# A change to a kernel

A Trainium2 kernel in raw Bass. Each change is traced through the code before it is run; then its result is given, and at the end why.

## The inputs

From the reference program:

~~~python
kernel_name = 'mk_gnn_ffn_d2_gnn_r8_e70db1'
~~~

The reference program's inputs, by name, type and shape:

~~~text
x: float32 [6250, 256]
src: int32 [206250]
dst: int32 [206250]
edge_type_500: int32 [206250]
L0_gnn_W1: float32 [256, 256]
L0_gnn_W2: float32 [256, 256]
L0_gnn_b: float32 [256]
L0_ffn_weight: float32 [256, 256]
L0_ffn_bias: float32 [256]
L1_gnn_relation_emb: float32 [500, 256]
L1_gnn_msg_w: float32 [4, 64, 64]
L1_gnn_msg_b: float32 [4, 64]
L1_gnn_upd_w: float32 [4, 64, 64]
L1_gnn_upd_b: float32 [4, 64]
L1_gnn_gate_w: float32 [1, 256]
L1_gnn_gate_b: float32 [1]
L1_ffn_attention_mask: float32 [8, 1, 1, 512]
L1_ffn_wr: float32 [256, 1]
L1_ffn_br: float32 [1]
L1_ffn_w1: float32 [256, 1024]
L1_ffn_b1: float32 [1024]
L1_ffn_w2: float32 [1024, 256]
L1_ffn_b2: float32 [256]
~~~

## The kernel

This version passes the check below. Parts that the changes do not touch are left out, as marked.

~~~python
import concourse.bass as bass
from concourse import mybir
from contextlib import ExitStack
F32 = mybir.dt.float32
BF16 = mybir.dt.bfloat16
F16 = mybir.dt.float16
I32 = mybir.dt.int32
ALU = mybir.AluOpType
ACT = mybir.ActivationFunctionType
AX = mybir.AxisListType.X
P = 128
N = 6250
D = 256
E = 206250
R = 500
H = 1024
NB = -(-N // P)
TAIL = N - (NB - 1) * P
W = 260
DW = D + 1
C = 35
WIN = C * P
SLOTS = NB * C
GRAN = 15
NP = 125
PER = E // NP
GROUPS = PER // GRAN
RG = 18
SG = 7
SPB = C // SG
EV = (C + 1) // 2
OD = C // 2
GR = 6
QG = EV // GR
RK = 4
RP = R // RK
EPB = 2 * QG
OPB = -(-OD // 2)
HT = H // P
HG = 30
HN = PER // HG
TC = -(-SLOTS // P)
TOP = N // 2 - 1
CB = -(-TOP // P)
CTAIL = TOP - (CB - 1) * P
FI = CB // 2 + 1
OUT_OF_REACH = 1 << 13
DIGITS = 10
TRIALS = 7
COUNTS = DIGITS + 3
EPS = 1e-5
UT = E // NP
SK = 3
U = 7
G = 8
class Chain:
    def __init__(self, eng, sem):
        self.eng, self.sem, self.base, self.n = eng, sem, 0, 0
    def __call__(self, ins):
        self.n += 1
        ins.then_inc(self.sem, 1)
        self.eng.wait_ge(self.sem, self.base + self.n)
    def enter(self, step, per):
        self.start, self.per = (self.base, self.n), per
        self.base, self.n = self.start[0] + self.start[1] + step * per, 0
    def leave(self, steps):
        assert self.n == self.per, (self.n, self.per)
        self.base, self.n = self.start[0] + self.start[1] + steps * self.per, 0
def program(nc, x, src, dst, etype, w1_0, w2_0, b_0, wf, bf, rel, msg_w, msg_b, upd_w, upd_b,
            gate_w, gate_b, wr, br, w1, b1, w2, b2, out):
    ctx = ExitStack()
    with ctx:
        def sb(name, shape, dt=F32):
            return ctx.enter_context(nc.sbuf_tensor(name, shape, dt))
        def sem(name):
            return ctx.enter_context(nc.semaphore(name))
        t1_d = nc.dram_tensor("t1_d", (NB * P, W), F32).ap()
        t2_d = nc.dram_tensor("t2_d", (NB * P, W), F32).ap()
        types_d = nc.dram_tensor("types_d", (SLOTS, P), F16).ap()
        rel_d = nc.dram_tensor("rel_d", (NB * QG, P, GR * DW), F32).ap()
        relw_d = nc.dram_tensor("relw_d", (R, DW), F32).ap()
        acc_d = nc.dram_tensor("acc_d", (NB * P, W), F32).ap()
        h_d = nc.dram_tensor("h_d", (NB * P, W), F32).ap()
        X = sb("X", [P, NB, D])
        accf = sb("accf", [P, NB * W])
        work = sb("work", [P, RG * W + 2 * GR * DW + GR * P + RK * GR * P])
        srci = sb("srci", [P, SLOTS], I32)
        dstf = sb("dstf", [P, SLOTS])
        both = sb("both", [P, 4 * 2 * D])
        sel = both[:, 0:2 * SG * P].rearrange("p (h j e) -> p h j e", h=2, e=P)
        zst = both[:, 0:4 * D].rearrange("p (r d) -> p r d", r=2)
        zts = both[:, 4 * D:8 * D].rearrange("p (r d) -> p r d", r=2)
        acc = accf[:, :].rearrange("p (b w) -> p b w", w=W)
        gath = work[:, 0:RG * W].rearrange("p (k w) -> p k w", w=W)
        o = RG * W
        relg = work[:, o:o + 2 * GR * DW].rearrange("p (h j w) -> p h j w", h=2, w=DW)
        types_h = work[:, o:o + TC * P // 2].bitcast(F16).rearrange("p (c e) -> p c e", e=P)
        o += 2 * GR * DW
        types_w = work[:, o:o + GR * P].bitcast(F16).rearrange("p (h n) -> p h n", h=2)
        types = types_w[:, :, :].rearrange("p h (j e) -> p h j e", e=P)
        o += GR * P
        oht = work[:, o:o + RK * GR * P].bitcast(BF16).rearrange("p (h t j e) -> p h t j e", h=2, t=RK, e=P)
        u_rows, u_rel, u_old = gath[0:NP, 0, :], gath[0:NP, 1, :], gath[0:NP, 2, :]
        u_edge = gath[0:NP, 3, :].bitcast(I32)[:, P:P + 3]
        u_dst = gath[0:NP, 3, :].bitcast(I32)[:, 0:NP]
        u_dstf, u_own = gath[0:NP, 4, 0:NP], gath[0:NP, 4, P:P + 1]
        src_n = work[0:NP, 0:PER].bitcast(I32)
        o = PER
        dst_n = work[0:NP, o:o + PER + 1].bitcast(I32)
        o += PER + 2
        hhi = work[0:NP, o:o + PER // 2].bitcast(BF16)
        o += PER // 2
        hlo = work[0:NP, o:o + PER // 2].bitcast(BF16)
        o += PER // 2
        ohlo = work[0:NP, o:o + HG * P].bitcast(BF16).rearrange("p (r l t) -> p r l t", r=2, l=P)
# ... lines 116 to 126 left out
        typf = accf[:, o + SLOTS:o + 2 * SLOTS]
        descent = dstf[0:NP, 0:PER]
        rel_sb = sel[:, :, :, :].rearrange("p h j e -> p (h j e)")[:, 0:RK * DW].rearrange("p (k w) -> p k w", w=DW)
        dsti = dstf[:, :].bitcast(I32)
        o = 2 * H
        f1 = work[:, 0:o].rearrange("p (t n) -> p t n", t=2)
        f2 = work[:, o:o + HT * D].rearrange("p (t n) -> p t n", t=HT)
        o += HT * D
        hid = work[:, o:o + 2 * HT * 2 * P].rearrange("p (r t n) -> p r t n", r=2, t=HT)
        o = 2 * H + HT * D
        place_lo = work[:, o:o + NB * P // 2].bitcast(BF16).rearrange("p (b l) -> p b l", l=P)
        o += NB * P // 2
        place_w = work[:, o:o + NB * CB].bitcast(BF16).rearrange("p (b q h) -> p b q h", q=2, h=CB)
        o += NB * CB
        place_hi = work[:, o:o + NB * CB // 2 + 1].bitcast(BF16)[:, 0:NB * CB].rearrange("p (b h) -> p b h", h=CB)
        hg = accf[:, 0:CB * W].rearrange("p (c w) -> p c w", w=W)
        base = X[:, 0:CB, :]
        relb = sb("relb", [P, 3, RK, DW + 1], BF16)
        tid = sb("tid", [P, RK])
        gw = sb("gw", [P, D])
        gprod = sb("gprod", [P, 2, D])
        gb = sb("gb", [P, 1])
        glog = sb("glog", [P, RK])
        ident = sb("ident", [P, P])
        ones = sb("ones", [P, P])
        iof = sb("iof", [P, P])
        iob = sb("iob", [P, P], BF16)
        zb = sb("zb", [P, P], BF16)
        w1s = sb("w1s", [P, 2, D])
        w2s = sb("w2s", [P, 2, D])
# ... lines 157 to 213 left out
        psE = ctx.enter_context(nc.psum_tensor("psE", [P, 4, 512], F32))
        psT = ctx.enter_context(nc.psum_tensor("psT", [P, 2, 512], F32))
        psY = ctx.enter_context(nc.psum_tensor("psY", [P, 2, 512], F32))
        psR = [psT[:, 0, :], psT[:, 1, :], psY[:, 0, :], psY[:, 1, :]]
# ... lines 218 to 255 left out
        s_pe = sem("s_pe")
# ... lines 257 to 303 left out
        s_rl = [sem(f"s_rl{h}") for h in range(2)]
# ... lines 305 to 311 left out
        def steps(eng, step):
            first = 3
            turns = (NB - first) // G
            for j in range(first):
                step(j, j % 2)
            with eng.Fori(0, turns) as i:
                for k in range(G):
                    step(first + G * i + k, (first + k) % 2)
            for j in range(first + G * turns, NB + 3):
                step(j, j % 2)
        def there(j):
            return not isinstance(j, int) or 0 <= j < NB
        block = ctx.enter_context(nc.Block())
        def loads(layer, b, k):
            r = k % RG
            per = 2 if r + RG < C else 1
            return (layer * NB + b) * per + k // RG + 1
        def group(layer, b, q):
            return (layer * NB + b) * QG + q
        def members(layer, q):
            return min(GR, (OD if layer else EV) - GR * q)
        def relations(layer, b, j):
            return layer * NB * EV + (OD if layer else EV) * b + j + 1
        half = RG // 2
        pairs = [list(range(j, min(j + 2, end))) for lo, end in ((0, half), (half, OD)) for j in range(lo, end, 2)]
        pair_of = {j: i for i, p in enumerate(pairs) for j in p}
        def bank(layer, b, j):
            return (j + j // half + 2 * (b % 2)) % 4 if layer else (EV * b + j) % 4
        @block.sync
        def _(sp):
# ... lines 342 to 345 left out
            sp.dma_start(dst_n[0:NP - 1, PER:PER + 1], dst.rearrange("(p e) -> p e", e=PER)[1:NP, 0:1],
                         allow_slow_non_contiguous=True).then_inc(s_dst, 16)
            sp.dma_start(rel_sb[0:RP, :, 0:D], rel.rearrange("(k p) d -> p k d", k=RK)).then_inc(s_gw, 16)
            sp.dma_start(gw[:, :], gate_w.broadcast_to([P, D])).then_inc(s_gw, 16)
            sp.dma_start(gb[:, :], gate_b.rearrange("(o d) -> o d", o=1).broadcast_to([P, 1])).then_inc(s_gw, 16)
            sp.dma_start(X[:, 0:NB - 1, :], x[0:(NB - 1) * P, :].rearrange("(b p) d -> p b d", p=P)).then_inc(s_x, 16)
            sp.dma_start(X[0:TAIL, NB - 1, :], x[(NB - 1) * P:N, :]).then_inc(s_x, 16)
            sp.wait_ge(s_relw, 1)
            sp.dma_start(relw_d.rearrange("(k p) d -> p k d", k=RK), rel_sb[0:RP, :, :]).then_inc(s_relwd, 16)
            sp.wait_ge(s_tp, 1)
            for c in range(NB // U):
# ... lines 357 to 367 left out
            def table(layer, dram):
                for c in range(NB // 7):
                    sp.wait_ge(s_trow, layer * NB + 7 * (c + 1))
                    sp.dma_start(dram.rearrange("(b p) w -> p b w", p=P)[:, 7 * c:7 * c + 7, :],
                                 acc[:, 7 * c:7 * c + 7, :]).then_inc(s_td, 16)
            def load_types(layer, b, q):
                g, n = group(layer, b, q), members(layer, q)
                row = layer * NB * EV + (OD if layer else EV) * b + GR * q
                if g >= 2:
                    sp.wait_ge(s_oht, g - 1)
                sp.dma_start(types_w[0:RP, g % 2, 0:n * P], types_d[row:row + n, :].rearrange(
                    "(o s) e -> o (s e)", o=1).broadcast_to([RP, n * P])).then_inc(s_tb[g % 2], 16)
            def store_rows(b, q):
                g = group(0, b, q)
                sp.wait_ge(s_relc, GR * (g + 1))
                sp.dma_start(rel_d[g, :, :], relg[:, g % 2, :, :].rearrange("p j w -> p (j w)")).then_inc(s_rst[g % 2], 16)
            def load_rows(b, q):
                g = group(0, b, q)
                if g >= 2:
                    sp.wait_ge(s_pe, 2 * (g - 1))
                sp.dma_start(relg[:, g % 2, :, :].rearrange("p j w -> p (j w)"), rel_d[g, :, :]).then_inc(s_rl[g % 2], 16)
            def unordered(layer):
                sp.load(any_drop, unsorted[0:1, 0:1])
                with sp.If_ne(any_drop, 0):
                    sp.wait_ge(s_uzero, layer + 1)
                    sp.dma_start(acc_d.rearrange("(b p) w -> p b w", p=P), acc[:, :, :]).then_inc(s_uacc, 16)
                    sp.wait_ge(s_uacc, 32 * layer + 16)
                    with sp.Fori(0, UT // SK) as i:
                        for k in range(SK):
                            e0 = (SK * i + k) * NP
                            for n, a in enumerate((src, dst, etype)):
                                sp.dma_start(u_edge[:, n:n + 1], a[bass.ds(e0, NP)].rearrange("(e o) -> e o", o=1),
                                             allow_slow_non_contiguous=True).then_inc(s_uload[k], 16)
                            sp.dma_start(u_dst, dst[bass.ds(e0, NP)].rearrange("(o e) -> o e", o=1).broadcast_to(
                                [NP, NP])).then_inc(s_uload[k], 16)
                            sp.wait_ge(s_uput[k], 16 * (layer * (UT // SK) + i) + 16)
                            sp.sem_inc(s_utile, 1)
                    sp.dma_start(acc[:, :, :], acc_d.rearrange("(b p) w -> p b w", p=P)).then_inc(s_uacc, 16)
                    sp.wait_ge(s_uacc, 32 * layer + 32)
# ... lines 407 to 419 left out
            load_types(1, 0, 1)
            sp.wait_ge(s_rst[0], 16 * (NB * QG - NB * QG // 2))
            sp.wait_ge(s_rst[1], 16 * (NB * QG // 2))
            load_rows(0, 0)
            load_rows(0, 1)
# ... lines 425 to 432 left out
            sp.wait_ge(s_mm, 2 * SLOTS)
            sp.wait_ge(s_oht, 2 * NB * QG)
            sp.dma_start(f1, w1.rearrange("(t p) n -> p t n", p=P)).then_inc(s_fw, 16)
            sp.dma_start(f2, w2.rearrange("(t p) n -> p t n", p=P)).then_inc(s_fw, 16)
# ... lines 437 to 443 left out
            sp.wait_ge(s_out, 16 * (NB // 7 + 1))
            sp.wait_ge(s_put, 16 * CB)
        @block.gpsimd
        def _(pool):
# ... lines 448 to 452 left out
            pool.memset(zb[:, :], 0.0).then_inc(s_const, 1)
            pool.iota(counted, [[1, P], [0, HG]], base=0, channel_multiplier=0, allow_small_or_imprecise_dtypes=True).then_inc(s_const, 1)
            pool.memset(tri[:, :], 1.0).then_inc(s_pool, 1)
            pool.iota(valid[:, :], [[P, NB]], base=0, channel_multiplier=1, allow_small_or_imprecise_dtypes=True).then_inc(s_const, 1)
            pool.iota(shift[:, :], [[-3, DIGITS]], base=3 * (DIGITS - 1), channel_multiplier=0).then_inc(s_const, 1)
            pool.iota(digit[:, :], [[1, TRIALS]], base=1, channel_multiplier=0).then_inc(s_const, 1)
            pool.iota(tid[:, :], [[RP, RK]], base=0, channel_multiplier=1, allow_small_or_imprecise_dtypes=True).then_inc(s_const, 1)
            pool.wait_ge(s_pool, 2)
            pool.affine_select(out=tri[:, :], in_=tri[:, :], compare_op=ALU.is_gt, fill=0.0, base=0,
# ... lines 462 to 464 left out
            def gathers(layer, table):
                for b in range(NB):
                    for k in range(C):
                        if k >= RG:
                            pool.wait_ge(s_mm, layer * SLOTS + C * b + k - RG + 1)
                        elif b > 0:
                            last = k + RG if k + RG < C else k
                            pool.wait_ge(s_mm, layer * SLOTS + C * (b - 1) + last + 1)
                        n = C * b + k
                        pool.indirect_dma_start(gath[:, k % RG, :], None, table, bass.IndirectOffsetOnAxis(
                            ap=srci[:, n:n + 1], axis=0)).then_inc(s_g[k % RG], 16)
            any_drop = pool.alloc_register("any_drop_pool")
            def unordered(layer, table):
                pool.load(any_drop, unsorted[0:1, 0:1])
                with pool.If_ne(any_drop, 0):
                    with pool.Fori(0, UT // SK) as i:
                        for k in range(SK):
                            n = layer * (UT // SK) + i
                            pool.wait_ge(s_uload[k], 64 * n + 64)
                            pool.sem_inc(s_turn, 1)
                            pool.wait_ge(s_td, 16 * (NB // 7) * (1 + layer))
                            pool.indirect_dma_start(u_rows, None, table, bass.IndirectOffsetOnAxis(
                                ap=u_edge[:, 0:1], axis=0)).then_inc(s_urows[k], 16)
                            if layer == 1:
                                pool.wait_ge(s_relwd, 16)
                                pool.indirect_dma_start(u_rel[:, 0:DW], None, relw_d, bass.IndirectOffsetOnAxis(
                                    ap=u_edge[:, 2:3], axis=0)).then_inc(s_urows[k], 16)
                            pool.wait_ge(s_uto, layer * UT + SK * i + k + 1)
                            pool.sem_inc(s_turn, 1)
                            pool.wait_ge(s_uacc, 32 * layer + 16)
                            pool.indirect_dma_start(u_old, None, acc_d, bass.IndirectOffsetOnAxis(
                                ap=u_edge[:, 1:2], axis=0)).then_inc(s_uold[k], 16)
                            pool.wait_ge(s_uadd, layer * UT + SK * i + k + 1)
                            pool.sem_inc(s_turn, 1)
                            pool.wait_ge(s_uacc, 32 * layer + 16)
                            pool.indirect_dma_start(acc_d, bass.IndirectOffsetOnAxis(ap=u_edge[:, 1:2], axis=0),
                                                    u_old, None).then_inc(s_uput[k], 16)
# ... lines 502 to 526 left out
            for k in range(4):
                pool.wait_ge(s_base[k], 16 * -(-(CB - k) // 4))
            for c in range(CB):
                rows = P if c < CB - 1 else CTAIL
                pool.wait_ge(s_fo, c + 3)
                pool.indirect_dma_start(out, bass.IndirectOffsetOnAxis(ap=picked[0:rows, c:c + 1], axis=0),
                                        base[0:rows, c, :], None).then_inc(s_put, 16)
        @block.tensor
        def _(pe):
# ... lines 536 to 543 left out
            pe.wait_ge(s_cnt, 1)
            nc.tensor.matmul(psY[:, 1, 0:NB + 2], ones[0:NP, :], cnt[0:NP, :], start=True, stop=True).then_inc(s_lo, 1)
            for n in range(HN):
                pe.wait_ge(s_oh, n + 1)
# ... lines 548 to 553 left out
            for c in range(TC):
# ... lines 555 to 557 left out
                pe.wait_ge(s_sc, c + 1)
                nc.tensor.transpose(psT[0:w, c % 2, 0:P], typf[:, P * c:P * c + w], ident[:, :]).then_inc(s_st, 1)
            pe.wait_ge(s_kneg, 1)
            for m in range(3):
# ... lines 562 to 566 left out
            def relation(layer, b, j):
                g = group(layer, b, j // GR)
                if j % GR == 0:
                    pe.wait_ge(s_oht, g + 1)
                if layer == 0:
                    if EV * b + j >= 4:
                        pe.wait_ge(s_relc, EV * b + j - 3)
                elif held[bank(1, b, j)]:
                    pe.wait_ge(s_po, held[bank(1, b, j)])
                if layer == 1:
                    held[bank(1, b, j)] = OPB * b + pair_of[j] + 1
                for t in range(RK):
                    for part in range(3):
                        ins = nc.tensor.matmul(psR[bank(layer, b, j)][:, 0:DW], oht[0:RP, g % 2, t, j % GR, :],
                                               relb[0:RP, part, t, 0:DW], start=(t == part == 0),
                                               stop=(t == RK - 1 and part == 2))
                ins.then_inc(s_rel, 1)
            def aggregate(layer, b, k):
                if k == 0 and b >= 2:
                    pe.wait_ge(s_ev, layer * NB + b - 1)
                if k % SG == 0:
                    pe.wait_ge(s_sel, (layer * NB + b) * SPB + k // SG + 1)
                if layer == 0:
                    pe.wait_ge(s_g[k % RG], 16 * loads(0, b, k))
                elif k % 2 == 0:
                    pe.wait_ge(s_pe, EPB * b + k // 6 + 1)
                else:
                    pe.wait_ge(s_po, OPB * b + pair_of[k // 2] + 1)
                half = ((layer * NB + b) * SPB + k // SG) % 2
                nc.tensor.matmul(psE[:, b % 2, 0:DW], sel[:, half, k % SG, :], gath[:, k % RG, 0:DW],
                                 start=(k == 0), stop=(k == C - 1)).then_inc(s_mm, 1)
            held = [0] * 4
            def edge_pass(layer):
                if layer == 1:
                    for j in range(3):
                        relation(1, 0, j)
                for b in range(NB):
                    for k in range(C):
                        if layer == 1 and k % 2:
                            j = k // 2 + 3
                            if j < OD:
                                relation(1, b, j)
                            elif b + 1 < NB:
                                relation(1, b + 1, j - OD)
                        aggregate(layer, b, k)
                        if layer == 0 and k % 2 == 0:
                            relation(0, b, k // 2)
            any_drop = pe.alloc_register("any_drop_pe")
            def unordered(layer):
                pe.load(any_drop, unsorted[0:1, 0:1])
                with pe.If_ne(any_drop, 0):
                    with pe.Fori(0, UT // SK) as i:
                        for k in range(SK):
                            n = layer * UT + SK * i + k
                            pe.wait_ge(s_usel, n + 1)
                            if layer == 0:
                                pe.wait_ge(s_urows[k], 16 * i + 16)
                            else:
                                pe.wait_ge(s_uprod, SK * i + k + 1)
                            nc.tensor.matmul(psE[0:NP, 0, 0:DW], sel[0:NP, 0, 0, 0:NP], u_rows[:, 0:DW],
                                             start=True, stop=True).then_inc(s_umm, 1)
            def dense(stage, nk, weights):
                first = stage * NB
                def turn(n, par, gap=1):
                    pe.wait_ge(s_z, n + 3)
                    pe.wait_ge(s_zts, n + gap)
                    for t in range(nk):
                        ins = nc.tensor.transpose(psT[:, par, t * P:t * P + P], zst[:, par, t * P:t * P + P], ident[:, :])
                    ins.then_inc(s_ztp, 1)
                def product(n, par, gap=1):
                    pe.wait_ge(s_zts, n + 3)
                    pe.wait_ge(s_yo, n + gap)
                    for t in range(nk):
                        ins = nc.tensor.matmul(psY[:, par, 0:D], zts[:, par, t * P:t * P + P], weights(t),
                                               start=(t == 0), stop=(t == nk - 1))
                    ins.then_inc(s_y, 1)
# ... lines 643 to 668 left out
            def turn_m(j, r, gap=1):
                pe.wait_ge(s_z, base_m + j + 3)
                pe.wait_ge(s_zts, base_m + j + gap)
                for t in range(2):
                    ins = nc.tensor.transpose(psT[:, r, t * P:t * P + P], zst[:, r, t * P:t * P + P], ident[:, :])
                ins.then_inc(s_ztp, 1)
            def messages_and_update(j, r):
                if there(j + 1):
                    turn_m(j + 1, 1 - r)
                if there(j):
                    pe.wait_ge(s_zts, base_m + j + 3)
                    pe.wait_ge(s_yo, base_m + j + (2 if isinstance(j, int) and j == 0 else 1))
                    for t in range(2):
                        ins = nc.tensor.matmul(psY[:, r, 0:D], zts[:, r, t * P:t * P + P], wt[:, 1, t, :],
# ... lines 683 to 700 left out
            with pe.Fori(0, COUNTS) as i:
                pe.wait_ge(s_hits, i + 1)
                nc.tensor.matmul(psE[:, 0, 0:TRIALS], ones[:, :], hits[:, :], start=True, stop=True).then_inc(s_total, 1)
            for n, marks in enumerate((tie, pick)):
                pe.wait_ge(s_hits, COUNTS + 1 + n)
                nc.tensor.matmul(psE[:, 1, 0:NB], tri[:, :], marks[:, :], start=True, stop=True)
                nc.tensor.matmul(psE[:, 2, 0:NB], ones[:, :], marks[:, :], start=True, stop=True).then_inc(s_total, 1)
            pe.wait_ge(s_place, 1)
            for b in range(NB):
# ... lines 710 to 713 left out
            def turn(m, par, blocks=2):
                pe.wait_ge(s_fz, m + 3)
                pe.wait_ge(s_fts, m + 1)
                for t in range(2):
                    for q in range(blocks):
                        ins = nc.tensor.transpose(psT[:, par, (2 * t + q) * P:(2 * t + q) * P + P],
                                                  zst[:, par, q * D + t * P:q * D + t * P + P], ident[:, :])
                ins.then_inc(s_ftp, 1)
            def feed(m, par, blocks=2):
                w = blocks * P
                pe.wait_ge(s_fts, m + 3)
                for ht in range(HT):
                    pe.wait_ge(s_hs, HT * m + ht + 1)
                    for t in range(2):
                        ins = nc.tensor.matmul(psE[:, ht % 4, 0:w], f1[:, t, ht * P:ht * P + P],
                                               zts[:, par, 2 * t * P:2 * t * P + w], start=(t == 0), stop=(t == 1))
                    ins.then_inc(s_hp, 1)
                for q in range(blocks):
                    pe.wait_ge(s_fc, 2 * m + q + 1)
                    for ht in range(HT):
                        pe.wait_ge(s_hs, HT * m + ht + 5)
                        ins = nc.tensor.matmul(psY[:, q, 0:D], hid[:, par, ht, q * P:q * P + P], f2[:, ht, :],
                                               start=(ht == 0), stop=(ht == HT - 1))
# ... lines 737 to 750 left out
        def _(act):
# ... lines 752 to 773 left out
            act.wait_ge(s_sq, 1)
            nc.scalar.activation(glog[0:RP, :], glog[0:RP, :], ACT.Sigmoid, bias=gb[0:RP, :]).then_inc(s_sqd, 1)
            act.wait_ge(s_sq, 2)
            nc.scalar.activation(degu[:, :], degu[:, :], ACT.Sqrt).then_inc(s_sqd, 1)
# ... lines 778 to 785 left out
            def block_out(layer, b):
                act.wait_ge(s_mm, layer * SLOTS + C * b + C)
                nc.scalar.copy(acc[:, b, 0:DW], psE[:, b % 2, 0:DW]).then_inc(s_ev, 1)
            def edge_pass(layer):
                act.wait_ge(s_td, (layer + 1) * 16 * (NB // 7))
                for b in range(NB):
                    for j in range(EV if layer == 0 else 0):
                        g = group(0, b, j // GR)
                        act.wait_ge(s_rel, relations(0, b, j))
                        if j % GR == 0 and g >= 2:
                            act.wait_ge(s_rst[g % 2], 16 * (g // 2))
                        nc.scalar.copy(relg[:, g % 2, j % GR, :], psR[bank(0, b, j)][:, 0:DW]).then_inc(s_relc, 1)
                        if j == 2 and b > 0:
                            block_out(0, b - 1)
                    if layer == 1:
                        block_out(1, b)
                if layer == 0:
                    block_out(0, NB - 1)
            def squares(b):
                act.wait_ge(s_ssq, b + 1)
                act.wait_ge(s_emb, b + 1)
                nc.scalar.activation(sqj[:, :], acc[:, b, 0:D], ACT.Square,
                                     accum_out=ssq[:, bass.ds(b, 1)]).then_inc(s_ssq, 1)
            def dense(stage, nk):
                def copy(n, par, gap=1):
                    act.wait_ge(s_ztp, n + 3)
                    act.wait_ge(s_y, n + gap)
                    nc.scalar.copy(zts[:, par, 0:nk * P], psT[:, par, 0:nk * P]).then_inc(s_zts, 1)
# ... lines 814 to 840 left out
            def rows_m(j, r):
                act.wait_ge(s_ztp, base_m + j + 1)
                nc.scalar.copy(zst[:, r, 0:D], acc[:, j, 0:D]).then_inc(s_z, 1)
            def turned_m(j, r, gap=1):
                act.wait_ge(s_ztp, base_m + j + 3)
                act.wait_ge(s_y, base_m + j + gap)
                nc.scalar.copy(zts[:, r, 0:D], psT[:, r, 0:D]).then_inc(s_zts, 1)
            def messages_and_update(j, r):
                if there(j + 2):
                    rows_m(j + 2, r)
                if there(j + 1):
                    turned_m(j + 1, 1 - r)
                if there(j - 1):
                    act.wait_ge(s_uztp, j + 2)
                    act.wait_ge(s_uy, j)
                    nc.scalar.copy(zts[:, 1 - r, D:2 * D], psE[:, 1 - r, 0:D]).then_inc(s_uzts, 1)
# ... lines 857 to 863 left out
            def feed(m, par, blocks=2):
                w = blocks * P
                for ht in range(HT):
                    act.wait_ge(s_hp, HT * m + ht + 1)
                    nc.scalar.activation(hid[:, par, ht, 0:w], psE[:, ht % 4, 0:w], ACT.Gelu_apprx_tanh,
                                         bias=b1s[:, ht:ht + 1]).then_inc(s_hs, 1)
# ... lines 870 to 874 left out
        def _(dve):
            v = nc.vector
            link = Chain(dve, s_dve)
            roots = [0]
            def root(t, ahead):
                roots[0] += 1
                ahead.then_inc(s_sq, 1)
                dve.wait_ge(s_sqd, roots[0])
                link(v.reciprocal(t, t))
            dve.sem_inc(s_z, 2)
            dve.sem_inc(s_uz, 2)
            dve.sem_inc(s_uyo, 2)
            dve.sem_inc(s_yo, 2)
            dve.sem_inc(s_fz, 2)
            dve.sem_inc(s_fts, 2)
            dve.sem_inc(s_fo, 2)
            dve.sem_inc(s_fc, 2)
            v.memset(X[:, NB - 1, :], 0.0)
            v.memset(dst_n[:, PER:PER + 1], 1 << 13).then_inc(s_pad, 1)
            def moments():
                link(v.tensor_tensor(sm0[:, :], st[:, :, 1], st[:, :, 4], ALU.add))
                link(v.tensor_scalar(mean[:, :], sm0[:, :], 0.5, None, ALU.mult))
                link(v.tensor_tensor(sm0[:, :], st[:, :, 1], st[:, :, 4], ALU.subtract))
                link(v.tensor_tensor(sm0[:, :], sm0[:, :], sm0[:, :], ALU.mult))
                link(v.tensor_tensor(sm1[:, :], st[:, :, 2], st[:, :, 5], ALU.add))
                link(v.tensor_scalar(sm1[:, :], sm1[:, :], 1.0 / D, EPS, ALU.mult, ALU.add))
                root(rstd[:, :], v.scalar_tensor_tensor(rstd[:, :], sm0[:, :], 0.25, sm1[:, :], ALU.mult, ALU.add))
            def normed(out, b):
                return v.tensor_scalar(out, X[:, b, :], mean[:, bass.ds(b, 1)], rstd[:, bass.ds(b, 1)],
                                       ALU.subtract, ALU.mult)
            dve.wait_ge(s_const, 12)
            link(v.tensor_scalar(starts[:, 0:NB], iof[:, 0:NB], float(P), None, ALU.mult))
# ... lines 907 to 944 left out
            for n in range(HN):
                if n >= 2:
                    dve.wait_ge(s_hmm, n - 1)
                for one_hot, bits, wide in ((ohlo, hlo, P), (ohhi, hhi, NB)):
                    ins = v.tensor_tensor(one_hot[:, n % 2, :, :],
                                          bits[:, HG * n:HG * n + HG].unsqueeze(1).broadcast_to([NP, wide, HG]),
                                          counted[:, 0:wide, :], ALU.is_equal)
                ins.then_inc(s_oh, 1)
            dve.wait_ge(s_edst, 16 * NB)
            v.tensor_tensor(dstf[:, :].rearrange("p (b k) -> p b k", k=C), dsti.rearrange("p (b k) -> p b k", k=C),
                            b128[:, :].unsqueeze(2).broadcast_to([P, NB, C]), ALU.subtract)
            dve.wait_ge(s_etyp, 16 * NB)
            t_in = typi.rearrange("p (b k) -> p b k", k=C)
            v.tensor_copy(typf[:, 0:NB * EV].rearrange("p (b j) -> p b j", j=EV), t_in[:, :, 0:C:2])
            v.tensor_copy(typf[:, NB * EV:SLOTS].rearrange("p (b j) -> p b j", j=OD), t_in[:, :, 1:C:2]).then_inc(s_cv, 1)
            dve.wait_ge(s_relwd, 16)
            for part in range(3):
                link(v.tensor_copy(relb[0:q, part, :, 0:DW], rel_sb[0:q, :, :]))
                if part < 2:
                    link(v.tensor_tensor(rel_sb[0:q, :, :], rel_sb[0:q, :, :], relb[0:q, part, :, 0:DW], ALU.subtract))
            dve.wait_ge(s_hist, 1)
            root(degu[:, :], v.tensor_scalar(degu[:, :], psY[:, 0, 0:NB], 1.0, None, ALU.max))
            dve.wait_ge(s_w, 16 * (3 + 32 + 8))
            for m in (1, 2):
                for bo, bi in ((0, 3), (1, 2), (2, 3)):
                    p0 = 64 * (bo % 2)
                    a = wraw[p0:p0 + 64, m, bo // 2, 64 * bi:64 * bi + 64]
                    ins = v.tensor_scalar(a, a, -1.0, None, ALU.mult)
            ins.then_inc(s_kneg, 1)
            dve.wait_ge(s_x, 32)
            with dve.Fori(0, NB // U) as i:
                for k in range(U):
# ... lines 977 to 986 left out
            for b in range(NB):
                v.tensor_scalar(acc[:, b, 0:D], X[:, b, :], mean[:, b:b + 1], rdeg[:, b:b + 1],
                                ALU.subtract, ALU.mult).then_inc(s_trow, 1)
            def pick_edges(layer, b, g):
                n = (layer * NB + b) * SPB + g
                if n >= 2:
                    dve.wait_ge(s_mm, SG * (n - 1))
                k = C * b + SG * g
                v.tensor_tensor(sel[:, n % 2, :, :], iof[:, :].unsqueeze(1).broadcast_to([P, SG, P]),
                                dstf[:, k:k + SG].unsqueeze(2).broadcast_to([P, SG, P]), ALU.is_equal).then_inc(s_sel, 1)
            def one_hots(layer, b, q):
                g, n = group(layer, b, q), members(layer, q)
                dve.wait_ge(s_tb[g % 2], 16 * (g // 2 + 1))
                if g >= 2:
                    before = g - 2
                    lb, bb, qb = before // (NB * QG), before % (NB * QG) // QG, before % QG
                    dve.wait_ge(s_rel, relations(lb, bb, GR * qb + members(lb, qb) - 1))
                for t in range(RK):
                    ins = v.tensor_scalar(oht[0:RP, g % 2, t, 0:n, :], types[0:RP, g % 2, 0:n, :], tid[0:RP, t:t + 1],
                                          None, ALU.is_equal)
                ins.then_inc(s_oht, 1)
            def even_products(b, e):
                g = group(0, b, e // 2)
                for i in range(3):
                    k = 6 * e + 2 * i
                    dve.wait_ge(s_g[k % RG], 16 * loads(1, b, k))
                if e % 2 == 0:
                    dve.wait_ge(s_rl[g % 2], 16 * (g // 2 + 1))
                r = 6 * e % RG
                rows = gath[:, r:r + 5:2, 0:DW]
                j = 3 * (e % 2)
                v.tensor_tensor(rows, rows, relg[:, g % 2, j:j + 3, :], ALU.mult).then_inc(s_pe, 1)
            def odd_products(b, o):
                j, n = pairs[o][0], len(pairs[o])
                dve.wait_ge(s_rel, relations(1, b, j + n - 1))
                for i in range(n):
                    k = 2 * (j + i) + 1
                    dve.wait_ge(s_g[k % RG], 16 * loads(1, b, k))
                first = bank(1, b, j)
                pair = (psT if first < 2 else psY)[:, first % 2:first % 2 + n, 0:DW]
                k0 = (2 * j + 1) % RG
                rows = gath[:, k0:k0 + 2 * n - 1:2, 0:DW]
                v.tensor_tensor(rows, rows, pair, ALU.mult).then_inc(s_po, 1)
            def edge_pass(layer):
                pick_edges(layer, 0, 0)
                one_hots(layer, 0, 0)
                if layer == 1:
                    even_products(0, 0)
                    odd_products(0, 0)
                for b in range(NB):
                    for k in range(C):
                        ahead, slot = (b, k + 5) if k + 5 < C else (b + 1, k + 5 - C)
                        if ahead < NB and slot % SG == 0:
                            pick_edges(layer, ahead, slot // SG)
                        ahead, slot = (b, k + 9) if k + 9 < C else (b + 1, k + 9 - C)
                        if ahead < NB and slot % 12 == 0 and slot // 12 < QG:
                            one_hots(layer, ahead, slot // 12)
                        if layer == 1:
                            ahead, slot = (b, k + 2) if k + 2 < C else (b + 1, k + 2 - C)
                            if ahead < NB and slot % 6 == 0:
                                even_products(ahead, slot // 6)
                            ahead, slot = (b, k + 2) if k + 2 < C else (b + 1, k + 2 - C)
                            if ahead < NB and slot % 2 and slot // 2 == pairs[pair_of[slot // 2]][0]:
                                odd_products(ahead, pair_of[slot // 2])
            any_drop = dve.alloc_register("any_drop_dve")
            def unordered(layer):
                dve.load(any_drop, unsorted[0:1, 0:1])
                with dve.If_ne(any_drop, 0):
                    v.memset(accf[:, :], 0.0).then_inc(s_uzero, 1)
                    with dve.Fori(0, UT // SK) as i:
                        for k in range(SK):
                            n = layer * UT + SK * i + k
                            dve.wait_ge(s_uload[k], 64 * (layer * (UT // SK) + i) + 64)
                            v.tensor_copy(u_dstf, u_dst)
                            v.tensor_copy(u_own, u_edge[:, 1:2]).then_inc(s_uown, 1)
                            dve.wait_ge(s_uown, n + 1)
                            dve.sem_inc(s_uto, 1)
                            v.tensor_scalar(sel[0:NP, 0, 0, 0:NP], u_dstf, u_own, None, ALU.is_equal).then_inc(s_usel, 1)
                            if layer == 1:
                                dve.wait_ge(s_urows[k], 16 * (UT // SK) + 32 * i + 32)
                                v.tensor_tensor(u_rows[:, 0:DW], u_rows[:, 0:DW], u_rel[:, 0:DW],
                                                ALU.mult).then_inc(s_uprod, 1)
                            dve.wait_ge(s_uold[k], 16 * (layer * (UT // SK) + i) + 16)
                            dve.wait_ge(s_umm, n + 1)
                            v.tensor_tensor(u_old[:, 0:DW], u_old[:, 0:DW], psE[0:NP, 0, 0:DW], ALU.add).then_inc(s_uadd, 1)
                    dve.wait_ge(s_uacc, 32 * layer + 32)
            edge_pass(0)
# ... lines 1074 to 1076 left out
            root(inq[:, :], v.tensor_scalar(inq[:, :], acc[:, :, D], 1.0, None, ALU.max))
            def sweep(stage, rows, step, after=None):
                dve.wait_ge(s_ztp, stage * NB + 2)
                rows(0, 0)
# ... lines 1081 to 1092 left out
            def freed(stage, j):
                dve.wait_ge(s_ztp, stage * NB + j + 1)
            def product(stage, j):
                dve.wait_ge(s_y, stage * NB + j + 3)
            def taken(stage, j):
                dve.wait_ge(s_yo, stage * NB + j + 3)
            def settle():
                link(v.memset(glog[:, 0:1], 0.0))
            def rows0(j, r):
                deg_j = degu[:, bass.ds(j, 1)]
                v.scalar_tensor_tensor(zst[:, r, 0:D], acc[:, j, 0:D], deg_j, tmp[:, r, :], ALU.mult, ALU.add)
                v.scalar_tensor_tensor(zst[:, r, D:2 * D], acc[:, j, 0:D], deg_j, tmp[:, r, :],
                                       ALU.mult, ALU.mult).then_inc(s_z, 1)
            def step0(j, r, first=False, left=G):
                if left > 1:
                    freed(0, j + 2)
                    rows0(j + 2, r)
                if left > 2:
                    normed(tmp[:, 1 - r, :], j + 3)
                product(0, j)
                v.scalar_tensor_tensor(gprod[:, r, :], psY[:, r, 0:D], has[:, bass.ds(j, 1)], b0s[:, :],
                                       ALU.mult, ALU.add).then_inc(s_yo, 1)
                taken(0, j)
                v.scalar_tensor_tensor(acc[:, j, 0:D], gprod[:, r, :], 0.01, gprod[:, r, :],
                                       ALU.mult, ALU.max).then_inc(s_emb, 1)
# ... lines 1118 to 1140 left out
            def rows1(j, r):
                normed(zst[:, r, 0:D], j).then_inc(s_z, 1)
            def moments_of(j):
                v.bn_stats(st[:, j, :], X[:, j, :])
            def step1(j, r, first=False, left=G):
                if left > 1:
                    freed(1, j + 2)
                    rows1(j + 2, r)
                product(1, j)
                v.tensor_tensor(gprod[:, r, :], psY[:, r, 0:D], bfs[:, :], ALU.add).then_inc(s_yo, 1)
                taken(1, j)
                v.tensor_tensor(X[:, j, :], X[:, j, :], gprod[:, r, :], ALU.add)
                if not first:
                    moments_of(j - 1)
# ... lines 1155 to 1161 left out
            for b in range(NB):
                v.tensor_scalar(acc[:, b, 0:D], X[:, b, :], mean[:, b:b + 1], rdeg[:, b:b + 1],
                                ALU.subtract, ALU.mult).then_inc(s_trow, 1)
            edge_pass(1)
            dve.wait_ge(s_ev, 2 * NB)
# ... lines 1167 to 1273 left out
            link(v.tensor_scalar(sm0[:, 0:CB], psE[:, 3, CB:2 * CB], float(P), None, ALU.mult))
            v.tensor_tensor(picked[:, :], sm0[:, 0:CB], psE[:, 3, 0:CB], ALU.add).then_inc(s_picked, 1)
            def rows(m, r, i, blocks=2):
                for q in range(blocks):
                    dve.wait_ge(s_h[2 * r + q], 16 * i + 16)
                dve.wait_ge(s_ftp, m + 1)
                v.tensor_copy(zst[:, r, 0:blocks * D].rearrange("p (q d) -> p q d", d=D),
                              hg[:, bass.ds(2 * m, blocks), 0:D]).then_inc(s_fz, 1)
            def turned(m, r, blocks=2):
                dve.wait_ge(s_ftp, m + 3)
                dve.wait_ge(s_fy, 2 * m + 1)
                w = blocks * P
                v.tensor_copy(zts[:, r, :].rearrange("p (t n) -> p t n", t=2)[:, :, 0:w],
                              psT[:, r, :].rearrange("p (t n) -> p t n", t=2)[:, :, 0:w]).then_inc(s_fts, 1)
            def finish(m, r, i, blocks=2):
                for q in range(blocks):
                    dve.wait_ge(s_base[2 * r + q], 16 * i + 16)
                    dve.wait_ge(s_fy, 2 * m + q + 3)
                    v.tensor_tensor(gprod[:, q, :], psY[:, q, 0:D], b2s[:, :], ALU.add).then_inc(s_fc, 1)
                    c = 2 * m + q
                    dve.wait_ge(s_fc, c + 3)
                    v.scalar_tensor_tensor(base[:, c, :], gprod[:, q, :], hg[:, c, D:DW], base[:, c, :],
                                           ALU.mult, ALU.add).then_inc(s_fo, 1)
                dve.wait_ge(s_fo, 2 * m + blocks + 2)
# ... lines 1298 to 1313 left out
_INS = ['x', 'src', 'dst', 'edge_type_500', 'L0_gnn_W1', 'L0_gnn_W2', 'L0_gnn_b', 'L0_ffn_weight', 'L0_ffn_bias',
        'L1_gnn_relation_emb', 'L1_gnn_msg_w', 'L1_gnn_msg_b', 'L1_gnn_upd_w', 'L1_gnn_upd_b', 'L1_gnn_gate_w',
        'L1_gnn_gate_b', 'L1_ffn_wr', 'L1_ffn_br', 'L1_ffn_w1', 'L1_ffn_b1', 'L1_ffn_w2', 'L1_ffn_b2']
def kernel(**inputs):
# ... lines 1318 to 1322 left out
    for name in _INS:
        a = _np.ascontiguousarray(inputs[name])
        arrays[f"in_{name}"] = a
        args.append(nc.dram_tensor(f"in_{name}", a.shape, mybir.dt.from_np(a.dtype), kind="ExternalInput").ap())
    args.append(nc.dram_tensor("out_0", (N, D), F32, kind="ExternalOutput").ap())
# ... lines 1328 to 1331 left out
~~~

## The check

Each version is built for the chip and then run in the instruction-level simulator with its race detector on. The run must end, and the outputs must be finite and agree with the reference within bounds. A version can fail by a data race, a semaphore race, a deadlock, NaN or inf, wrong values, a read of memory that it has not written, or a refusal by the build. The simulator fills memory that was never written with NaN and refuses most reads of bytes that still belong to an earlier tile.

## Change 1, to the kernel above

~~~diff
--- before.py
+++ after.py
@@ -5,6 +5,7 @@
 BF16 = mybir.dt.bfloat16
 F16 = mybir.dt.float16
 I32 = mybir.dt.int32
+F32R = mybir.dt.float32r
 ALU = mybir.AluOpType
 ACT = mybir.ActivationFunctionType
 AX = mybir.AxisListType.X
@@ -30,14 +31,14 @@
 SPB = C // SG
 EV = (C + 1) // 2
 OD = C // 2
-GR = 6
+GR = 3
 QG = EV // GR
 RK = 4
 RP = R // RK
-EPB = 2 * QG
+EPB = QG
 OPB = -(-OD // 2)
 HT = H // P
-HG = 30
+HG = 15
 HN = PER // HG
 TC = -(-SLOTS // P)
 TOP = N // 2 - 1
@@ -83,7 +84,8 @@
         h_d = nc.dram_tensor("h_d", (NB * P, W), F32).ap()
         X = sb("X", [P, NB, D])
         accf = sb("accf", [P, NB * W])
-        work = sb("work", [P, RG * W + 2 * GR * DW + GR * P + RK * GR * P])
+        work = sb("work", [P, 2 * H + HT * D + 2 * HT * 2 * P])
+        oht = sb("oht", [P, 2, RK, GR, P], F32R)
         srci = sb("srci", [P, SLOTS], I32)
         dstf = sb("dstf", [P, SLOTS])
         both = sb("both", [P, 4 * 2 * D])
@@ -98,8 +100,6 @@
         o += 2 * GR * DW
         types_w = work[:, o:o + GR * P].bitcast(F16).rearrange("p (h n) -> p h n", h=2)
         types = types_w[:, :, :].rearrange("p h (j e) -> p h j e", e=P)
-        o += GR * P
-        oht = work[:, o:o + RK * GR * P].bitcast(BF16).rearrange("p (h t j e) -> p h t j e", h=2, t=RK, e=P)
         u_rows, u_rel, u_old = gath[0:NP, 0, :], gath[0:NP, 1, :], gath[0:NP, 2, :]
         u_edge = gath[0:NP, 3, :].bitcast(I32)[:, P:P + 3]
         u_dst = gath[0:NP, 3, :].bitcast(I32)[:, 0:NP]
@@ -136,12 +136,11 @@
         o = 2 * H + HT * D
         place_lo = work[:, o:o + NB * P // 2].bitcast(BF16).rearrange("p (b l) -> p b l", l=P)
         o += NB * P // 2
-        place_w = work[:, o:o + NB * CB].bitcast(BF16).rearrange("p (b q h) -> p b q h", q=2, h=CB)
-        o += NB * CB
-        place_hi = work[:, o:o + NB * CB // 2 + 1].bitcast(BF16)[:, 0:NB * CB].rearrange("p (b h) -> p b h", h=CB)
+        place_w = dstf[:, 0:NB * CB].bitcast(BF16).rearrange("p (b q h) -> p b q h", q=2, h=CB)
+        place_hi = srci[:, 0:NB * CB // 2 + 1].bitcast(BF16)[:, 0:NB * CB].rearrange("p (b h) -> p b h", h=CB)
         hg = accf[:, 0:CB * W].rearrange("p (c w) -> p c w", w=W)
         base = X[:, 0:CB, :]
-        relb = sb("relb", [P, 3, RK, DW + 1], BF16)
+        relb = sb("relb", [P, 2, RK, DW + 1], F32R)
         tid = sb("tid", [P, RK])
         gw = sb("gw", [P, D])
         gprod = sb("gprod", [P, 2, D])
@@ -384,7 +383,7 @@
             def load_rows(b, q):
                 g = group(0, b, q)
                 if g >= 2:
-                    sp.wait_ge(s_pe, 2 * (g - 1))
+                    sp.wait_ge(s_pe, g - 1)
                 sp.dma_start(relg[:, g % 2, :, :].rearrange("p j w -> p (j w)"), rel_d[g, :, :]).then_inc(s_rl[g % 2], 16)
             def unordered(layer):
                 sp.load(any_drop, unsorted[0:1, 0:1])
@@ -576,10 +575,10 @@
                 if layer == 1:
                     held[bank(1, b, j)] = OPB * b + pair_of[j] + 1
                 for t in range(RK):
-                    for part in range(3):
-                        ins = nc.tensor.matmul(psR[bank(layer, b, j)][:, 0:DW], oht[0:RP, g % 2, t, j % GR, :],
-                                               relb[0:RP, part, t, 0:DW], start=(t == part == 0),
-                                               stop=(t == RK - 1 and part == 2))
+                    for part in range(2):
+                        ins = nc.tensor.matmul(psR[bank(layer, b, j)][:, 0:DW + 1], oht[0:RP, g % 2, t, j % GR, :],
+                                               relb[0:RP, part, t, :], start=(t == part == 0),
+                                               stop=(t == RK - 1 and part == 1))
                 ins.then_inc(s_rel, 1)
             def aggregate(layer, b, k):
                 if k == 0 and b >= 2:
@@ -589,7 +588,7 @@
                 if layer == 0:
                     pe.wait_ge(s_g[k % RG], 16 * loads(0, b, k))
                 elif k % 2 == 0:
-                    pe.wait_ge(s_pe, EPB * b + k // 6 + 1)
+                    pe.wait_ge(s_pe, EPB * b + k // (2 * GR) + 1)
                 else:
                     pe.wait_ge(s_po, OPB * b + pair_of[k // 2] + 1)
                 half = ((layer * NB + b) * SPB + k // SG) % 2
@@ -890,6 +889,7 @@
             dve.sem_inc(s_fo, 2)
             dve.sem_inc(s_fc, 2)
             v.memset(X[:, NB - 1, :], 0.0)
+            v.memset(relb[:, :, :, :].bitcast(F32), 0.0)
             v.memset(dst_n[:, PER:PER + 1], 1 << 13).then_inc(s_pad, 1)
             def moments():
                 link(v.tensor_tensor(sm0[:, :], st[:, :, 1], st[:, :, 4], ALU.add))
@@ -958,10 +958,9 @@
             v.tensor_copy(typf[:, 0:NB * EV].rearrange("p (b j) -> p b j", j=EV), t_in[:, :, 0:C:2])
             v.tensor_copy(typf[:, NB * EV:SLOTS].rearrange("p (b j) -> p b j", j=OD), t_in[:, :, 1:C:2]).then_inc(s_cv, 1)
             dve.wait_ge(s_relwd, 16)
-            for part in range(3):
-                link(v.tensor_copy(relb[0:q, part, :, 0:DW], rel_sb[0:q, :, :]))
-                if part < 2:
-                    link(v.tensor_tensor(rel_sb[0:q, :, :], rel_sb[0:q, :, :], relb[0:q, part, :, 0:DW], ALU.subtract))
+            link(v.tensor_copy(relb[0:q, 0, :, 0:DW], rel_sb[0:q, :, :]))
+            link(v.tensor_tensor(rel_sb[0:q, :, :], rel_sb[0:q, :, :], relb[0:q, 0, :, 0:DW].bitcast(F32), ALU.subtract))
+            link(v.tensor_copy(relb[0:q, 1, :, 0:DW], rel_sb[0:q, :, :]))
             dve.wait_ge(s_hist, 1)
             root(degu[:, :], v.tensor_scalar(degu[:, :], psY[:, 0, 0:NB], 1.0, None, ALU.max))
             dve.wait_ge(s_w, 16 * (3 + 32 + 8))
@@ -1006,16 +1005,14 @@
                                           None, ALU.is_equal)
                 ins.then_inc(s_oht, 1)
             def even_products(b, e):
-                g = group(0, b, e // 2)
-                for i in range(3):
+                g = group(0, b, e)
+                for i in range(GR):
                     k = 6 * e + 2 * i
                     dve.wait_ge(s_g[k % RG], 16 * loads(1, b, k))
-                if e % 2 == 0:
-                    dve.wait_ge(s_rl[g % 2], 16 * (g // 2 + 1))
+                dve.wait_ge(s_rl[g % 2], 16 * (g // 2 + 1))
                 r = 6 * e % RG
                 rows = gath[:, r:r + 5:2, 0:DW]
-                j = 3 * (e % 2)
-                v.tensor_tensor(rows, rows, relg[:, g % 2, j:j + 3, :], ALU.mult).then_inc(s_pe, 1)
+                v.tensor_tensor(rows, rows, relg[:, g % 2, :, :], ALU.mult).then_inc(s_pe, 1)
             def odd_products(b, o):
                 j, n = pairs[o][0], len(pairs[o])
                 dve.wait_ge(s_rel, relations(1, b, j + n - 1))
@@ -1030,6 +1027,7 @@
             def edge_pass(layer):
                 pick_edges(layer, 0, 0)
                 one_hots(layer, 0, 0)
+                one_hots(layer, 0, 1)
                 if layer == 1:
                     even_products(0, 0)
                     odd_products(0, 0)
@@ -1039,8 +1037,8 @@
                         if ahead < NB and slot % SG == 0:
                             pick_edges(layer, ahead, slot // SG)
                         ahead, slot = (b, k + 9) if k + 9 < C else (b + 1, k + 9 - C)
-                        if ahead < NB and slot % 12 == 0 and slot // 12 < QG:
-                            one_hots(layer, ahead, slot // 12)
+                        if ahead < NB and slot % 6 == 0 and slot // 6 < QG:
+                            one_hots(layer, ahead, slot // 6)
                         if layer == 1:
                             ahead, slot = (b, k + 2) if k + 2 < C else (b + 1, k + 2 - C)
                             if ahead < NB and slot % 6 == 0:
~~~

### Trace

1. Hunks in order.
 - `F32R` is added.
 - GR goes 6 to 3, so QG = 18/3 = 6; EPB = QG = 6; HG goes 30 to 15, so HN = 110.
 - `work` shrinks; `oht` becomes its own F32R tensor.
 - `place_w` moves to `dstf`, `place_hi` to `srci`.
 - `relb` becomes two F32R parts of width 258.
 - `load_rows` waits on `s_pe` g-1.
 - Relation matmuls use two parts over 258 columns in the `psR` banks.
 - `aggregate` divides by 2*GR.
 - A memset of `relb` is added, and its fill is rewritten.
 - `even_products` handles one group per call.
 - `one_hots` gets a second prologue call and stride 6.

2. Size of `work`. The new width is 2048 + 2048 + 4096 = 8192 words. `hid` starts at 4096 and ends at 8192, exactly. `gath` ends at 4680, `relg` takes 2·3·257 = 1542 and ends at 6222, and `types_w` ends at 6606. `types_h` is 14·64 = 896 words, 4680 to 5576. In the count phase `hlo` ends at 4952 and `ohlo` takes 15·128 = 1920, ending at 6872. `ohhi` is defined in left-out lines; two halves of 49·15 bf16 would be 735 words, ending at 7607. `place_lo` ends at 4096 + 3136 = 7232. All printed views fit.

3. SBUF growth. `work` loses 3412 words (13648 B), `oht` adds 3072 words (12288 B), and `relb` goes from 6192 B to 8256 B. The net is +704 B. Allocations are partly left out, so the total cannot be formed; the growth is small.

4. Do the moved place buffers trample live data? `place_w` needs 49·25 = 1225 words of 1715 in `dstf`; `place_hi` needs 613 of 1715 in `srci`. The last reader of `dstf` is `pick_edges`, on the same Vector queue. The last readers of `srci` are the layer 1 gathers. Vector passes `dve.wait_ge(s_ev, 2 * NB)`; ScalarE raises that after `s_mm` reaches its end, and each of those matmuls follows a product whose Vector instruction waited on `s_g`. So gathers have completed. The writes of the place buffers are in left-out lines, but they belong to the later selection phase. `unordered` touches neither buffer. Closed for the printed lines.

5. Are the F32R operands legal and written? Both matmul operands are F32R, and the output is fp32 in one bank: 258 of 512 columns. `oht` is written by `tensor_scalar` under its F32R name. `relb` columns 0 to 256 are written by `tensor_copy` under F32R. Column 257 is written only by `v.memset(relb[:, :, :, :].bitcast(F32), 0.0)`, a zero, exact in any rounding. Whether the builder objects to an fp32 producer of that column is something the Trainium skill does not say; this stays a residual risk of H. The vector engine page gives a strict FIFO with 4-byte output; Vector passes `link` waits between the memset and the later copies, and PE waits on `s_oht`, incremented much later by Vector.

6. Is the split right? Part 0 is the rounded copy, the subtraction reads it back through `bitcast(F32)`, and part 1 copies the remainder. Each step is under `link`, so each read follows a completed write, as the vector page's read-after-write warning demands. A one-hot row selects hi + lo over t = 0..3. `start` is set only at t = part = 0 and `stop` at t = 3, part = 1, so the bank group is opened once. Consumers read 0:DW, and column 257 sums zeros.

7. Does the schedule of `one_hots` cover every group? Prologue: q = 0, 1. In block 0, slot = k + 9 hits 12, 18, 24, 30 at k = 3, 9, 15, 21: q = 2 to 5. Then k = 26 gives the next block's q = 0 and k = 32 its q = 1. Later blocks repeat this. No group is missed or doubled: `s_oht` ends at 588 = 2·49·6, which SP awaits.

8. Layer 0 deadlock? q = 2 at k = 3 waits for `s_rel` 3. PE gives that after aggregate 4, needing only selection group 0. q = 3 at k = 9 waits for relation 5 after aggregate 10; selection 1 was issued at k = 2. Relation 3 needs `s_oht` 2, from the prologue. q = 4 at k = 15 waits for relation 8 after aggregate 16; selection 2 issued at k = 9. q = 5 at k = 21 waits for relation 11 after aggregate 22; selection 3 at k = 16. At k = 26 the wait is for relation 14, aggregate 28; selection 4 at k = 23. At k = 32 it is relation 17, aggregate 34. Each is satisfiable.

9. Layer 1 deadlock? PE runs relations three ahead. Relation 3 at k = 1 needs group 1, which is exactly the new prologue call. That call waits for the last layer 0 group's relations, complete by then, and for `load_types(1, 0, 1)`, issued before SP's row loads. q = 3 at k = 9 waits for relation 5, issued at PE k = 5 after aggregates 0 to 4, covered by the prologue products. q = 4 waits for relation 8 at PE k = 11; its bank 0 is freed by pair 2, made at Vector k = 7. q = 5 waits for relation 11 at PE k = 17; bank 0 is freed by pair 4 at k = 15. The next q = 1 at k = 32 waits for the last group of two members, relation 16, at PE k = 27; pair 11,12 is made at k = 21 and even product 4 at k = 22. Satisfiable.

10. Even products. e = 0..5 pairs with group 6b + e; k = 6e, 6e+2, 6e+4 reaches 34, inside C. Three gathered rows match three `relg` rows. `s_pe` rises six per block, matching `EPB * b + k // 6 + 1`. `load_rows` for g waits for g-1, so product g-2 has finished with the half; that product itself waited on `s_rl`, so no two increments of one semaphore overlap.

11. Stores and types. ScalarE waits `16 * (g // 2)` on `s_rst` before refilling a half. `s_rst` ends at 147 loads per half, as SP awaits. Type loads wait on `s_oht` g-1, meaning group g-2 is consumed. The SP loop bodies are left out. With types prefetched two groups ahead, `one_hots` g follows even product g-2 (k = 6g-9 against 6g-14, and 26 against 22 over the block edge), so their interleaving has slack.

12. Weighing. No printed line shows a fault. The riskiest access is the double-buffered `oht`/`relg` with halved groups, closed by the `s_rel` wait in `one_hots` and `s_pe` g-1. Residual risks are a builder rule for the fp32 memset of F32R data, and unseen slices of `work`. The forecast is a pass.

Verdict before the run: it passes the check (chance of passing: 75 in 100).

### Result

The version passed the check. It also gave the right result on a Trainium2 chip.

## Why change 1 passed

A near version deadlocked:

~~~text
DeadlockException: Deadlock detected!
simulate(): machine quiescent with 5 timeline(s) still parked — deadlock:
  Core 0: ACT waits for PE, PE waits for DVE, DVE waits for ACT.
  The program has branches, so an instruction said to be still to come may never run.
  Core 0: ACT is stuck at I-45885 (EventSemaphore, just before kernel.py:796): s_rel (Sem131) is 879 and must be >= 880. PE I-30859 (Matmult, kernel.py:579) would add 1, but comes 8 instructions after I-30851, where PE is stuck; 835 more instructions would add to it.
[cut]
~~~

From that version to this one:

~~~diff
--- before.py
+++ after.py
@@ -890,5 +890,4 @@
             dve.sem_inc(s_fc, 2)
             v.memset(X[:, NB - 1, :], 0.0)
-            v.memset(oht[:, :, :, :, :].bitcast(F32), 0.0)
             v.memset(relb[:, :, :, :].bitcast(F32), 0.0)
             v.memset(dst_n[:, PER:PER + 1], 1 << 13).then_inc(s_pad, 1)
@@ -1029,4 +1028,5 @@
                 pick_edges(layer, 0, 0)
                 one_hots(layer, 0, 0)
+                one_hots(layer, 0, 1)
                 if layer == 1:
                     even_products(0, 0)
~~~

The easiest place to break was the start of a layer. With `GR = 3` the loop looks nine slots ahead, so its first group in block 0 is slot 12 at k = 3, which is q = 2. Slot 6, q = 1, lies before the loop's reach. `one_hots(layer, 0, 1)` supplies it. The kernel before the change needed one prologue call, because its groups began at slots 0, 12 and 24, and k = 3 reached q = 1.

The near version lacked that call. TensorE waits by count, `pe.wait_ge(s_oht, g + 1)`, so each later call stood in for the missing one until the layer's last group. Layer 0 then makes 293 increments, while its last group, g = 293, needs 294.

The message fits: 879 = 293 · 3 relations are done, and ScalarE waits for number 880, block 48, j = 15, the first of that group. The Matmult named lies 8 instructions on, the last of a relation's 4 · 2. The 835 further adders are 2 in layer 0 and 17 · 49 = 833 in layer 1.

VectorE, past its last layer 0 call, waits for ScalarE; likely this is an `s_ev` wait after `edge_pass(0)`, in a left-out line. The deciding rule, increments must reach the waited count, comes from the code's `wait_ge`. With the call, each layer makes 294 and the total is 588.

The trace in hindsight. The forecast was right. Step 7 decided it: it counts the prologue's q = 0, 1 and the loop's q = 2 to 5, ending at 588. Steps 8 and 9 then use the second prologue call in both layers.

Two phrases are false. Step 5, "The vector engine page gives a strict FIFO": that wording is on the PSUM and TensorE pages. Step 11, "147 loads per half": `s_rst` counts stores to `rel_d`, 147 per half.

Step 12 names the `s_rel` and `s_pe` waits as the closing lines and leaves out the prologue call. Steps 2, 4 and 11 rest partly on left-out lines. The result settles the doubts about the fp32 memset of `relb` under F32R and about the unseen slices of `work`.

To carry over. When a group size is halved under a fixed look-ahead, list which groups the loop's first trips reach, let the prologue issue the rest, and check that the increments summed up to each layer's end reach the last count that layer waits for.
